# A change to a kernel

A Trainium2 kernel in raw Bass. Each change is traced through the code before it is run; then its result is given, and at the end why.

## The inputs

From the reference program:

~~~python
kernel_name = 'mk_xattn_ffn_d2_seqx_r8_ec6e37'
~~~

The reference program's inputs, by name, type and shape:

~~~text
x: float32 [4, 512, 128]
ctx_1024: float32 [4, 154, 128]
mask_BxS2_if0: int32 [4, 154]
L0_xattn_Wk: float32 [128, 128]
L0_xattn_bk: float32 [128]
L0_xattn_Wv: float32 [128, 128]
L0_xattn_bv: float32 [128]
L0_xattn_Wq: float32 [128, 128]
L0_xattn_bq: float32 [128]
L0_xattn_Woff: float32 [80, 128]
L0_xattn_boff: float32 [80]
L0_xattn_Wo: float32 [128, 128]
L0_xattn_bo: float32 [128]
L0_ffn_gate_w: float32 [32, 128]
L0_ffn_w1: float32 [32, 128, 96]
L0_ffn_w3: float32 [32, 128, 96]
L0_ffn_w2: float32 [32, 96, 128]
L0_ffn_e_bias: float32 [32]
L1_xattn_Wq: float32 [16, 128, 8]
L1_xattn_bq: float32 [16, 8]
L1_xattn_Wk: float32 [16, 128, 8]
L1_xattn_bk: float32 [16, 8]
L1_xattn_Wv: float32 [16, 128, 8]
L1_xattn_bv: float32 [16, 8]
L1_xattn_gamma: float32 [128]
L1_xattn_beta: float32 [128]
L1_ffn_gate_W: float32 [8, 128]
L1_ffn_W_gate: float32 [8, 512, 128]
L1_ffn_W_up: float32 [8, 512, 128]
L1_ffn_W_down: float32 [8, 128, 512]
~~~

## The kernel

This version passes the check below. Parts that the changes do not touch are left out, as marked.

~~~python
import math
from collections import namedtuple
from contextlib import ExitStack
import concourse.bass as bass
from concourse import mybir
F32 = mybir.dt.float32
F32R = mybir.dt.float32r
BF16 = mybir.dt.bfloat16
I32 = mybir.dt.int32
U32 = mybir.dt.uint32
ALU = mybir.AluOpType
ACT = mybir.ActivationFunctionType
AX_X = mybir.AxisListType.X
P = 128
B, S, D = 4, 512, 128
M = 154
H, HD = 16, 8
NK = 5
QT = S // P
GH = 4
NG = H // GH
# ... lines 22 to 30 left out
TOKENS = B * S
# ... lines 32 to 66 left out
XPAIRS, YPAIRS = 6, 3
KV_BANKS = (7, 6)
VALUE_BANKS = (5, 4)
GU_BANKS, ROWS_BANK = (1, 5), 3
TABLE_BANKS = (2, 4)
TABLE_PIECES = 6
TABLE_STEP = 63
EARLY_KEYS_STEP = ALL_STEPS + 2
KEYS_PAIR, VALUES_PAIR, TABLE_PAIR, BANDS_PAIR, SHARES_PAIR, ROWS_PAIR = 0, 1, 1, 9, 17, 20
TAIL_PAIRS = (18, 20, 22, 24)
FILLS_PAIR = 6
SCATTERS_EARLY = 8
GATHERS_PAIR, SUMS_PAIR = 35, 42
XB0, YB0 = 12, 6
SHIFTED = (0, 1, 7, 13, 19)
SCALED = [it for it in range(1, SINK - 1) if it + 1 not in SHIFTED]
K1 = 2
CHUNKS = F1D // P
TILES = K1 * TOKENS // P + E1 - 1
PAD_ROW = K1 * TOKENS
SCALED_RESULTS = tuple((b, (1,)) for b in range(B))
LANES_MADE = 4
GATHERED = [16 * K0 * B // 2] * QT + [0] * 2
XBUFS, YBUFS = 6, 3
PERIOD = 3 * NG
FRONT_FIRST, BACK_LAST = -11, 25
MAX_FIRST = -5
GATHER_FIRST, ADD_FIRST = -22, -14
Q_SLOTS = {-7: 0, -5: 1, -4: 2, -2: 3}
MAX_UNITS = []
for _g in range(NG):
    MAX_UNITS += [("max", _g, 0), ("max", _g, 1)]
    if _g >= 1:
        MAX_UNITS.append(("turn", _g - 1, 0))
# ... lines 101 to 106 stand in the diff
SIDE = {}
for _r in range(FRONT_FIRST, PERIOD * (B - 1) + BACK_LAST + 1):
    for _b in range(B):
        _q = _r - PERIOD * _b
        if _q in (3, 6, 9, 12):
            SIDE["ott", _b, _q // 3 - 1] = len(SIDE)
    for _b in range(B):
        _q = _r - PERIOD * _b
        if _q == -8:
            SIDE["xn2T", _b, 0] = len(SIDE)
        if _q in Q_SLOTS:
            SIDE["q", _b, Q_SLOTS[_q]] = len(SIDE)
        if _q == 23:
            SIDE["xn3T", _b, 0] = len(SIDE)
        if _q == 25:
            SIDE["cost", _b, 0] = len(SIDE)
SPLIT_SLOTS = [25 + n for n in range(10)] + [38 + n for n in range(5)]
EXPERT_LOADS = 8
LOAD_STEPS = [8 + 4 * n for n in range(EXPERT_LOADS)]
N_CONSTS, N_LATE = 16, 19
INDEX_STEP = 17
TABLE_IN_RANGE = "the tile table is made on the chip: row sums of tile counts bounded by the shapes, and an expert held to the last one"
Norm = namedtuple("Norm", "st mv log rstd shift")
_OUTS = [((B, S, D), "float32")]
class Steps:
    def __init__(self, eng, sem):
        self.eng, self.sem, self.n = eng, sem, 0
    def tick(self, ins):
        self.n += 1
        return ins.then_inc(self.sem, 1)
    def settle(self):
        if self.n:
            self.eng.wait_ge(self.sem, self.n)
    def link(self, ins):
        self.tick(ins)
        self.settle()
def seq_kernel(nc, a, out):
    ctx = ExitStack()
    with ctx:
# ... lines 146 to 149 left out
        PS = ctx.enter_context(nc.psum_tensor("PS", [P, 8, 512], F32))
        index = nc.dram_tensor("index", [2, HK, S], BF16).ap()
# ... lines 152 to 156 left out
        pcol = sb("pcol", [P, 10 + GH])
        jmask = sb("jmask", [P, GH])
        jmaskb = sb("jmaskb", [P, GH], BF16)
        locrow = sb("locrow", [HK, S])
# ... lines 161 to 176 left out
        bqk1 = sb("bqk1", [P, 2, NG])
        bmask = sb("bmask", [P, 2, NG])
# ... lines 179 to 213 left out
        xnT = ssb("xnT", [D, S])
        qT = ssb("qT", [D, S])
        dxf = ssb("dxf", [HK, S])
        ibf = ssb("ibf", [HK, S], BF16)
        v0 = ssb("v0", [HK, S])
        v1 = xn0[0:HK].rearrange("p t d -> p (t d)")
        vi = ssb("vi", [HK, S], I32)
# ... lines 221 to 223 left out
        oh = ssb("oh", [P, SLOTS_OH, GH + 1, S], BF16)
        gs = ssb("gs", [P, 2, S])
        mski = gs[0:HK].rearrange("p a s -> p (a s)")[:, 0:B * M].bitcast(I32).rearrange("p (b m) -> p b m", b=B)
        qhg = ssb("qhg", [P, 2, NG, QT, GH * HD])
        dxg = ssb("dxg", [P, 2, NG, NK, QT * GH])
        pk = ssb("pk", [P, NK, 2, QT * GH, HD])
        vv = ssb("vv", [P, 3, QT * GH, HD, NK, 2])
        first_tabs = [vv[:, i].rearrange("p q c k s -> p (q c k s)")[:, 0:S] for i in range(2)]
# ... lines 232 to 237 left out
        ctxT = ssb("ctxT", [D, S])
# ... lines 239 to 253 left out
        Kb2 = ksb("Kb2", [P, B, NG, P], F32R)
        V2d = ksb("V2d", [P, B, NG, P])
        V1 = ksb("V1", [P, B, NG * P])
        NMp = ksb("NMp", [P, 2, QT, P])
        ctailp = ksb("ctailp", [D, B, P])
        p_ctx = ExitStack()
        psb = lambda name, shape, dt=F32: sb(name, shape, dt, p_ctx)
        x0 = psb("x0", [P, XB0, D])
        xT0 = psb("xT0", [D, 2, 2 * P])
        s0 = psb("s0", [I0, 2, 2 * P])
        h0 = psb("h0", [I0, 2, 2 * P])
        y0 = psb("y0", [P, YB0, D])
        tabi1 = psb("tabi1", [1, 2, PART_TILES], I32)
        tsel = psb("tsel", [P, NT * K0 // PARTS, E0])
        apart = psb("apart", [P, 2968])
        tabi0 = psb("tabi0", [1, 2, PART_TILES], I32)
        apart1 = psb("apart1", [P, 80])
        ktmp = psb("ktmp", [P, 2 * B, NG // 2, M])
        khi = psb("khi", [P, 2 * B, NG // 2, M], F32R)
        tn = psb("tn", [P, 4, E0])
        tni = psb("tni", [P, E0], I32)
        tpast = psb("tpast", [P, 2, E0])
        ttab = psb("ttab", [P, 4])
        tsum = psb("tsum", [P, 2, 16 + E0])
        yskip = psb("yskip", [P, PARTS, E0])
        apart2 = psb("apart2", [P, 52])
        wgu0 = psb("wgu0", [D, 2, 2, 2 * I0])
        tabi = (tabi0, tabi1)
        w0 = psb("w0", [D, E0 * 2 * I0])
        wd0 = psb("wd0", [I0, E0 * D])
        p_ctx.close()
        a_ctx = kv_ctx
        asb = lambda name, shape, dt=F32: sb(name, shape, dt, a_ctx)
        qf = asb("qf", [P, 2, NG, S], F32R)
# ... lines 288 to 297 stand in the diff
        pnT = asb("pnT", [D, S])
        xn3T = asb("xn3T", [D, S])
        xn3 = xn1
        with ExitStack() as raw_ctx:
            wg1r = sb("wg1r", [D, E1 * F1D], F32, raw_ctx)
            wu1r = sb("wu1r", [D, E1 * F1D], F32, raw_ctx)
        wg1l = asb("wg1l", [D, E1 * F1D], F32R)
        wu1l = asb("wu1l", [D, E1 * F1D], F32R)
        a_ctx.close()
        top_ctx.close()
        f_ctx = ExitStack()
        fsb = lambda name, shape, dt=F32: sb(name, shape, dt, f_ctx)
        wg1h = fsb("wg1h", [D, E1 * F1D], F32R)
        wu1h = fsb("wu1h", [D, E1 * F1D], F32R)
        wd1 = fsb("wd1", [P, E1 * F1D])
        sR = fsb("sR", [P, NT, E1])
        sE = fsb("sE", [P, NT, E1])
        sG = fsb("sG", [P, NT, E1])
        sQ = fsb("sQ", [P, NT, E1])
        sT = fsb("sT", [P, NT, E1])
        srow = fsb("srow", [P, 4, NT])
        scol = fsb("scol", [P, 6, E1])
        smx = fsb("smx", [E1, 1])
        onesm = fsb("onesm", [P, P])
        keepm = fsb("keepm", [P, NT, E1])
        wdesc = fsb("wdesc", [P, E1])
        rbest = fsb("rbest", [P, 2, NT])
        pick = fsb("pick", [P, K1, NT, E1])
        pickb = fsb("pickb", [P, NT + 1, E1], BF16)
        tcnt = fsb("tcnt", [P, 2, E1])
        tcnti = fsb("tcnti", [P, E1], I32)
        tlow = fsb("tlow", [P, E1, E1])
        tend = fsb("tend", [P, E1])
        pose = fsb("pose", [P, K1, NT, E1])
        posi = fsb("posi", [P, 3, K1 * NT], I32)
        posf = fsb("posf", [P, 2, K1 * NT])
        tiles_of = fsb("tiles_of", [P, K1 * NT, 3, TILES], BF16)
        lane_of = fsb("lane_of", [P, K1 * NT, P], BF16)
        owner = fsb("owner", [1, TILES, E1])
        ownerf = fsb("ownerf", [1, 2, TILES])
        owneri = fsb("owneri", [1, TILES], I32)
        tabv = fsb("tabv", [P, 3, TILES])
        rowi = fsb("rowi", [P, TILES], I32)
        spare = fsb("spare", [P, TILES])
        tok = fsb("tok", [P, TILES], I32)
        dst = fsb("dst", [P, TILES], I32)
        xg = fsb("xg", [P, XBUFS, D])
        xgh = fsb("xgh", [D, 2, P], F32R)
        xgl = fsb("xgl", [D, 2, P], F32R)
        sg1 = fsb("sg1", [P, 2, F1D])
        h1 = fsb("h1", [P, 2, F1D])
        hT1 = fsb("hT1", [P, 2, F1D])
        yo = fsb("yo", [P, YBUFS, D])
        zb = fsb("zb", [P, B, K1, QT, D])
        f_ctx.close()
        names = """consts_in late_in experts0_in consts_made
            var0 rs0 shifts_ready xn0_ready bias_added tails prep_ps prep_read index_ready index_out tab_f tab_split tab_ready
            t2_ready oh_in0 oh_in1 oh_in2 oh_in3 oh_in4 oh_tail oh_main g_ps g_ev pt_ps pt_used vv_used sc_in sc_exp
            pkr_ready sc_raw peak_ready share_ready coef_ready vw_ready comb_done post_ps post_read var1 rs1 xn1_ready scored mask_ready rows_made
# ... lines 357 to 363 stand in the diff
            z_scaled z_in0 z_in1 z_in2 z_in3
            xg_ps xgh_ready xgl_ready gate_ps upp_ps sg1_ready h1_ready hT1_ps hT1_ready y1_ps yo_ready
            sk_row_in sk_row_exp sk_row_ln sk_part_max sk_col_max sk_col_spread sk_col_in sk_col_exp
            sk_part_sum sk_col_sum sk_col_ln sk_col_inv sk_ones""".split()
        assert len(names) == len(set(names))
        s = {n: sem(n) for n in names}
        block = ctx.enter_context(nc.Block())
        INV_SQRT = 1.0 / math.sqrt(HD)
        def prep_use(b, use):
            return len(PREP_USES) * b + PREP_USES.index(use)
        def prep_turn(b, use):
            return prep_use(b, use) if b else FIRST_TURNS.index(use)
        def prep_bank(b, use):
            return PS[:, 4 if b else FIRST_BANKS[use], :]
        def table_slots(b, first, second):
            return ((first if b else "tab1", "tab1", 1), (second if b else "tab0", "tab0", 0))
        def post_use(b, use):
            return len(POST_USES) * b + POST_USES.index(use)
        def steps():
            for g in range(ALL_STEPS + STEPS + POST_LAST + 1 - STEPS):
                yield g
        def parts(g):
            b, n = divmod(g, STEPS)
            preps = [(b + 1, n)] if b + 1 < B and n < PREP_SLOTS else []
            posts = [(b - d, part) for d in (2, 1) if 0 <= b - d < B - 1 for part in POST_SLOTS.get(n + STEPS * (d - 1), ())]
            return preps, posts
        @block.sync
        def _(sp):
            sp.dma_start(XR[:, 0:QT], a["x"][0:1].rearrange("a (t p) d -> p (a t) d", p=P)).then_inc(s["consts_in"], 16)
            consts = [(ident[:], a["ident"]), (wq0[:], a["wq0"]), (bq0[:], a["bq0"]), (bcol[:], a["bcol"]), (cx[:], a["cx"]),
                      (mski[:], a["mask"]),
                      (woff[:], a["woff"]), (pcol[:], a["pcol"]), (jmask[:], a["jmask"]), (locrow[:], a["locrow"]),
                      (wkv[:], a["wkv"]), (bkv[:], a["bkv"]), (vrow[:], a["vrow"]), (vtail[:], a["vtail"]),
                      (bkvp[:], a["bkvp"])]
            assert len(consts) + 1 == N_CONSTS
            for dst_, src in consts:
                sp.dma_start(dst_, src).then_inc(s["consts_in"], 16)
            late = [(XR[:, QT:], a["x"][1:].rearrange("a (t p) d -> p (a t) d", p=P)), (irow[:], a["irow"]), (upper[:], a["upper"]), (bo[:], a["bo"]), (wo[:], a["wo"]), (gw0[:], a["gw0"]),
                    (eb0[:], a["eb0"]), (ebase[:], a["ebase"]), (efill[:], a["ebase"]), (vtailp[:], a["vtailp"]), (lower[:], a["lower"]),
                    (wq1[:], a["wq1"]), (wk1[:], a["wk1"]), (wv1[:], a["wv1"]),
                    (bqk1[:], a["bqk1"]), (bv1[:], a["bv1"]), (gamma[:], a["gamma"]), (beta[:], a["beta"]), (gw1[:], a["gw1"])]
            assert len(late) == N_LATE
            for dst_, src in late:
                sp.dma_start(dst_, src).then_inc(s["late_in"], 16)
            sp.wait_ge(s["consts_made"], 2)
# ... lines 409 to 428 left out
            def spread(g):
# ... lines 430 to 436 left out
                sp.dma_start(oh[:, g % SLOTS_OH, 0:GH, :], rows.unsqueeze(0).to_broadcast([P, GH, S])).then_inc(landed, 16)
                sp.dma_start(oh[:, g % SLOTS_OH, GH, :], rows.unsqueeze(0).to_broadcast([P // GH, GH, S])).then_inc(landed, 16)
# ... lines 439 to 476 left out
            def store_rows(b):
# ... lines 478 to 480 left out
                sp.dma_start(xrows[b * S:(b + 1) * S].rearrange("(t p) d -> p t d", p=P), xn3[:, b % 2]).then_inc(s["xrows_out"], 16)
# ... lines 482 to 487 left out
            sp.wait_ge(s["ot_ps"], B * NG)
            sp.wait_ge(s["ot_ev"], B * NG)
# ... lines 490 to 502 left out
        def _(pool):
            pool.memset(nil[:], 0.0).then_inc(s["consts_made"], 1)
            pool.memset(T2[:], 0.0).then_inc(s["consts_made"], 1)
            pool.memset(rmask[:, QT, :], 0.0).then_inc(s["consts_made"], 1)
            pool.wait_ge(s["consts_in"], 16 * N_CONSTS)
            pool.tensor_copy(jmaskb[:], jmask[:]).then_inc(s["consts_made"], 1)
            c = Steps(pool, s["pool_step"])
            def prep(b, n):
                if n == 0:
                    for i in range(2):
                        if b:
                            pool.wait_ge(s["prep_ps"], prep_use(b - 1, "tab1") + 1)
                        src = cx[:, b, P + i:P + i + 32].unsqueeze(2).to_broadcast([D, 32, GH])
                        pool.tensor_copy(ctail[:, i, :].rearrange("p (r j) -> p r j", j=GH), src).then_inc(s["tails"], 1)
                if n == 3:
                    if b == 0:
                        pool.wait_ge(s["late_in"], 16 * N_LATE)
                        pool.tensor_copy(irowb[:], irow[:]).then_inc(s["consts_made"], 1)
                        pool.tensor_copy(upperb[:], upper[:]).then_inc(s["consts_made"], 1)
                        pool.memset(onesb[:], 1.0).then_inc(s["consts_made"], 1)
                        for i in range(2):
                            pool.tensor_scalar(bmask[:, i], bqk1[:, i], pcol[:, 3 + i:4 + i], None, ALU.mult).then_inc(s["consts_made"], 1)
# ... lines 525 to 557 left out
            def weigh_values(q, half, g):
# ... lines 559 to 562 left out
                w = coef[:, q % 2, mine].rearrange("p q k s -> p q (k s)").unsqueeze(2).to_broadcast([P, QT * GH // 2, HD, NK * 2])
# ... lines 564 to 594 left out
            for z in (V2d[:], NMp[:]):
# ... lines 596 to 651 left out
            def split_expert(n):
# ... lines 653 to 656 left out
                if n % 5 == 0:
                    pool.wait_ge(s["ot_ps"], NG * (n // 5 + 1))
# ... lines 659 to 668 left out
            def unit_reached(r):
                u, part = divmod(r, 3)
                pool.wait_ge(s[("s_b", "s_a", "ot_ps")[part]], u + 1)
# ... lines 672 to 705 left out
        def _(act):
            logs = Steps(act, s["act_step"])
            def deviation(nrm, x, n, ts=slice(0, QT)):
                act.wait_ge(s["var" + x], n)
                logs.link(act.activation(nrm.log[:, ts], nrm.mv[:, ts, 1], ACT.Ln, bias=pcol[:, 8 + GH:9 + GH]))
                act.activation(nrm.rstd[:, ts], nrm.log[:, ts], ACT.Exp, scale=-0.5).then_inc(s["rs" + x], 1)
            def norm_apply(nrm, src, to, b, use):
                act.wait_ge(s["shifts_ready"], SHIFT_USES.index((use, b)) + 1)
                for t in range(QT):
                    last = act.activation(to[:, t, :], src[:, t, :], ACT.Identity, bias=nrm.shift[:, t:t + 1], scale=nrm.rstd[:, t:t + 1])
                return last
            def prep(b, n):
# ... lines 718 to 726 left out
                if n == 4:
                    act.wait_ge(s["prep_ps"], prep_turn(b, "qT") + 1)
                    act.activation(qT[:], prep_bank(b, "qT"), ACT.Identity, bias=bcol[:, 0:1]).then_inc(s["prep_read"], 1)
                if n == 6:
                    act.wait_ge(s["prep_ps"], prep_turn(b, "off") + 1)
                    act.activation(v0[:], prep_bank(b, "off")[0:HK], ACT.Identity, bias=bcol[0:HK, 1:2]).then_inc(s["prep_read"], 1)
            def keys(i):
                act.wait_ge(s["k_ps"], i + 1)
                for j in range(2):
                    g = 2 * (i % 2) + j
                    src, bias = PS[:, KV_BANKS[i % 2], j * 256:j * 256 + M], bqk1[:, 1, g:g + 1]
                    act.activation(ktmp[:, i, j, :], src, ACT.Identity, bias=bias)
                    last = act.activation(khi[:, i, j, :], src, ACT.Identity, bias=bias)
                last.then_inc(s["k_ev"], 1)
            def spread_band(n):
# ... lines 742 to 744 left out
                act.mul(Kbd[:, b, gs_, j, 0:M], ktmp[:, i], pcol[:, 8 + j:9 + j]).then_inc(s["kbd_ready"], 1)
# ... lines 746 to 755 left out
            def post(b, n):
# ... lines 757 to 768 left out
                if n == 16:
                    act.wait_ge(s["post_ps"], post_use(b, "lg") + 1)
                    act.activation(rsc[:], PS[:, 3, 0:QT * E0].rearrange("p (t e) -> p t e", t=QT), ACT.Exp, scale=-1.0)\
                       .then_inc(s["post_read"], 1)
                    act.wait_ge(s["post_read"], post_use(b, "lg") + 1)
                    logs.link(act.activation(rsc[:], rsc[:], ACT.Ln, bias=pcol[:, 6:7]))
                    act.activation(rsc[:], rsc[:], ACT.Exp, scale=-1.0).then_inc(s["scored"], 1)
            def last_post():
# ... lines 777 to 791 left out
                for h, ts in enumerate(HALVES):
                    act.wait_ge(s["post_ps"], first + 6 + h + 1)
                    lg = PS[:, LG_BANKS[h], ts.start * E0:ts.stop * E0].rearrange("p (t e) -> p t e", e=E0)
                    logs.link(act.activation(rsc[:, ts], lg, ACT.Exp, scale=-1.0))
                    logs.link(act.activation(rsc[:, ts], rsc[:, ts], ACT.Ln, bias=pcol[:, 6:7]))
                    act.activation(rsc[:, ts], rsc[:, ts], ACT.Exp, scale=-1.0).then_inc(s["scored"], 1)
# ... lines 798 to 800 left out
            def tail_one_hot(g):
# ... lines 802 to 804 left out
                logs.link(act.activation(tail, tail, ACT.Abs, bias=pcol[:, 1:2], scale=-1.0))
                act.activation(tail, tail, ACT.Relu, bias=pcol[:, 6:7], scale=-1.0).then_inc(s["oh_tail"], 1)
# ... lines 807 to 812 left out
            for g in steps():
# ... lines 814 to 826 left out
                if g > NK and g % NK == 3 and g < ALL_STEPS + NK:
                    q = g // NK - 1
                    act.wait_ge(s["sc_in"], q + 1)
                    act.activation(ee[:], sc[:], ACT.Exp, scale=0.5 * INV_SQRT).then_inc(s["sc_exp"], 1)
# ... lines 831 to 850 left out
                act.wait_ge(s["zeros_made"], 1)
                for j in range(GH):
                    w = slice(32 * j, 32 * j + 32)
                    last = act.copy(V2d[w, b, :, w], bank[w].rearrange("p (g j c) -> p g j c", g=NG, j=GH)[:, :, j, :])
                last.then_inc(s["v_ev"], 1)
            copy_pair(0)
            for m in range(PAIRS + 2):
                if m + 1 < PAIRS:
                    copy_pair(m + 1)
                if m < PAIRS:
                    act.wait_ge(s["gu_ps"], m + 1)
                    if m >= 2:
                        act.wait_ge(s["h0_ready"], m - 1)
                    act.activation(s0[:, m % 2], PS[0:I0, GU_BANKS[m % 2], 0:2 * P], ACT.Silu).then_inc(s["s0_ready"], 1)
                if m >= 2:
                    u = m - 2
                    act.wait_ge(s["y0_ready"], u + 1)
                    part, v = divmod(u, PART_PAIRS)
                    act.dma_start(ys[part][2 * v * P:(2 * v + 2) * P].rearrange("(i p) d -> p i d", i=2),
                                  y0[:, 2 * (u % YPAIRS):2 * (u % YPAIRS) + 2, :]).then_inc(s["tile_out%d" % (u % YPAIRS)], 16)
                if m == KEYS_PAIR:
                    keys(7)
                if m == VALUES_PAIR:
                    values(3)
                if m >= FILLS_PAIR and (m - FILLS_PAIR) % 2 == 0 and (m - FILLS_PAIR) // 2 < (E0 - SP_FILLS) // FILLS_AT_ONCE:
                    if m == FILLS_PAIR:
                        act.wait_ge(s["tables_made"], 3)
                    fill_ends((m - FILLS_PAIR) // 2)
                if 0 <= m - BANDS_PAIR < 4 * B:
                    spread_band(m - BANDS_PAIR)
                if m in TAIL_PAIRS:
                    tail_values(TAIL_PAIRS.index(m))
            act.preload_act_table_set("natural_log_exp_and_others")
# ... lines 884 to 902 stand in the diff
                    if u >= 1:
                        act.wait_ge(s["ot_ps"], u)
                    act.wait_ge(s["s_b"], u + 1)
                    act.activation(Ex[:, 2:4, :], PS[:, 0:2, :], ACT.Exp, scale=INV_SQRT).then_inc(s["e_b"], 1)
                    act.wait_ge(s["s_c"], u + 1)
                    act.activation(Ex2[:], PS[:, 5, :], ACT.Exp, scale=INV_SQRT).then_inc(s["e_c"], 1)
                if part == 1:
                    act.wait_ge(s["s_a"], u + 1)
                    act.activation(Ex[:, 0:2, :], PS[:, 0:2, :], ACT.Exp, scale=INV_SQRT).then_inc(s["e_a"], 1)
                if part == 2:
                    act.wait_ge(s["ot_ps"], u + 1)
                    if u >= 1:
                        act.wait_ge(s["side_ps"], SIDE["ott", (u - 1) // NG, (u - 1) % NG] + 1)
                    act.copy(ots[:], PS[:, 5, :]).then_inc(s["ot_ev"], 1)
            for r in range(FRONT_FIRST, PERIOD * (B - 1) + BACK_LAST + 1):
                for b in range(B):
                    q = r - PERIOD * b
                    if 0 <= q < PERIOD:
                        exponentials(b, q // 3, q % 3)
                for b in range(B):
                    q = r - PERIOD * b
                    if q == -10:
                        deviation(NA, "0", B + b + 1)
                    if q == -8:
                        act.wait_ge(s["side_ps"], SIDE["xn2T", b, 0] + 1)
                        act.copy(pnT[:], PS[:, 4, :]).then_inc(s["side_read"], 1)
                    if q in Q_SLOTS:
                        query(b, Q_SLOTS[q])
                    if q == 15:
                        deviation(NB, "1", B + 1 + b + 1)
                    if q == 21:
                        deviation(NC, "3", b + 1)
                    if q == 23:
                        act.wait_ge(s["side_ps"], SIDE["xn3T", b, 0] + 1)
                        act.copy(xn3T[:], PS[:, 4, :]).then_inc(s["side_read"], 1)
# ... lines 938 to 958 left out
            act.activation(tiles_of[:, :, 1, :], tiles_of[:, :, 0, :], ACT.Identity, scale=pcol[:, 0:1]).then_inc(s["tiles_made"], 1)
# ... lines 960 to 990 left out
        def _(dve):
            dve.wait_ge(s["consts_in"], 16 * N_CONSTS)
            dve.wait_ge(s["consts_made"], 4)
            def norm_stats(c, nrm, src, var, done=0):
                for t in range(done, QT):
                    last = dve.bn_stats(nrm.st[:, t, :], src[:, t, :])
# ... lines 997 to 1000 left out
            def norm_apply(nrm, src, to, x, n):
                dve.wait_ge(s["rs" + x], n)
                for t in range(QT):
                    last = dve.tensor_scalar(to[:, t, :], src[:, t, :], nrm.mv[:, t, 0:1], nrm.rstd[:, t:t + 1], ALU.subtract, ALU.mult)
# ... lines 1005 to 1010 left out
            def prep(b, n):
# ... lines 1012 to 1017 left out
                if b == 0 and n == 5:
                    for i in range(B):
                        c.link(dve.tensor_copy(mskf[:], mski[:, i]))
                        c.link(dve.reduce_sum(len3[:, i, 0:1], mskf[:], AX_X))
# ... lines 1022 to 1026 left out
                if n == 9:
                    dve.wait_ge(s["prep_ps"], prep_turn(b, "qhg") + 1)
                    dve.tensor_tensor(qhg[:, b % 2].rearrange("p g t e -> p t g e"),
                                      prep_bank(b, "qhg").rearrange("p (t g e) -> p t g e", t=QT, g=NG),
                                      bq0[:].rearrange("p (g e) -> p g e", g=NG).unsqueeze(1).to_broadcast([P, QT, NG, GH * HD]),
                                      ALU.add).then_inc(s["prep_read"], 1)
                if n == 7:
                    dve.wait_ge(s["prep_read"], prep_use(b, "off") + 1)
                    c.link(dve.scalar_tensor_tensor(out=v0[:], in0=v0[:], scalar=pcol[0:HK, 2:3], in1=locrow[:], op0=ALU.add, op1=ALU.add))
# ... lines 1036 to 1052 left out
                for i, (at, use, ch) in enumerate(table_slots(b, 11, 13)):
                    if n == at:
# ... lines 1055 to 1064 left out
                        if b:
                            dve.sem_inc(s["prep_read"], 1)
                        elif use == "tab0":
                            dve.sem_inc(s["prep_read"], 2)
# ... lines 1069 to 1080 left out
            def post(b, n):
# ... lines 1082 to 1103 left out
                if n == 20:
                    with nc.allow_low_precision("sums of zeros and ones, at most one"):
                        dve.reduce_sum(rmask[:, 0:QT, :], roh[:].rearrange("p t k e -> p t e k"), AX_X).then_inc(s["mask_ready"], 1)
                if n == 21:
                    w = w0all[:, b * QT:(b + 1) * QT, :]
                    c.link(dve.tensor_tensor(rtmp[:], roh[:], rsc[:].unsqueeze(2).to_broadcast([P, QT, K0, E0]), ALU.mult))
                    c.link(dve.reduce_sum(w, rtmp[:], AX_X))
                    c.link(dve.reduce_sum(rsum[:, 0, :], w, AX_X))
                    c.link(dve.reciprocal(rsum[:, 1, :], rsum[:, 0, :]))
                    c.tick(dve.tensor_tensor(w, w, rsum[:, 1, :].unsqueeze(2).to_broadcast([P, QT, K0]), ALU.mult))
                if n == 23:
# ... lines 1115 to 1119 left out
                    dve.sem_inc(s["post_read"], 1)
# ... lines 1121 to 1124 left out
                    c.link(dve.reduce_sum(rowf[:, mine, :], rtmp[:], AX_X))
                    dve.tensor_copy(row0[:, mine, :], rowf[:, mine, :]).then_inc(s["rows_made"], 1)
                    c.tick(dve.tensor_copy(chosen[:, mine, :], rif[:, :, 0:K0]))
            def last_post():
# ... lines 1129 to 1161 left out
                def masks(ts):
                    with nc.allow_low_precision("sums of zeros and ones, at most one"):
                        dve.reduce_sum(rmask[:, ts, :], roh[:, ts].rearrange("p t k e -> p t e k"), AX_X).then_inc(s["mask_ready"], 1)
                def rows_of(h, ts):
# ... lines 1166 to 1170 left out
                    c.link(dve.reduce_sum(rowf[:, mine, :], rtmp[:, ts], AX_X))
# ... lines 1172 to 1182 left out
            def tile_table(part, n):
# ... lines 1184 to 1198 left out
                if n == 3:
                    c.tick(dve.tensor_copy(ends, sums[:, 16:]))
                    c.link(dve.tensor_scalar(tpast[:, 0, :], sums[:, 16:], pcol[:, 0:1], None, ALU.is_le))
                    c.link(dve.tensor_tensor(tpast[:, 1, :], tpast[:, 0, :], skip, ALU.mult))
                if n == 4:
                    c.tick(dve.reduce_sum(ttab[:, 3:4], tpast[:, 0, :], AX_X))
                    c.link(dve.reduce_sum(ttab[:, 0:1], tpast[:, 1, :], AX_X))
                    c.link(dve.tensor_tensor(ends, ends, ntile, ALU.subtract))
                if n == 5:
                    c.tick(dve.scalar_tensor_tensor(out=yskip[:, part], in0=ends, scalar=-float(P), in1=ebase[:, part], op0=ALU.mult, op1=ALU.add))
                    c.tick(dve.tensor_scalar(ttab[:, 1:2], ttab[:, 3:4], float(E0 - 1), None, ALU.min))
                    c.link(dve.scalar_tensor_tensor(out=ttab[:, 0:1], in0=pcol[:, 0:1], scalar=float(P), in1=ttab[:, 0:1], op0=ALU.mult, op1=ALU.add))
                    if part:
                        c.link(dve.tensor_scalar(ttab[:, 0:1], ttab[:, 0:1], float(part * PART_ROWS), None, ALU.add))
                    dve.sem_inc(s["table_ready"], 1)
# ... lines 1214 to 1217 left out
            def last_shares(n):
# ... lines 1219 to 1222 left out
                if n == 1:
                    c.link(dve.reduce_sum(w, rtmp[:], AX_X))
                if n == 2:
                    c.link(dve.reduce_sum(rsum[:, 0, :], w, AX_X))
                    c.link(dve.reciprocal(rsum[:, 1, :], rsum[:, 0, :]))
                    c.link(dve.tensor_tensor(w, w, rsum[:, 1, :].unsqueeze(2).to_broadcast([P, QT, K0]), ALU.mult))
            def products(points):
                return dve.reduce_sum(pkr[:, points].rearrange("p k s q -> p (k s q)"),
                                      pk[:, points].rearrange("p k s q c -> p (k s q) c"), AX_X)
            def peak(q):
                dve.wait_ge(s["sc_raw"], q + 1)
                dve.reduce_max(sm[:, 0, :], sc[:].rearrange("p k q -> p q k"), AX_X).then_inc(s["peak_ready"], 1)
            def share(q):
                dve.wait_ge(s["sc_exp"], q + 1)
                c.link(dve.reduce_sum(sm[:, 1, :], ee[:].rearrange("p k q -> p q k"), AX_X))
                dve.reciprocal(sm[:, 2, :], sm[:, 1, :]).then_inc(s["share_ready"], 1)
            def combine(q):
# ... lines 1240 to 1243 left out
                dve.reduce_sum(ctok[:, :, g * GH * HD:(g + 1) * GH * HD],
                               vv[:, q % 3].rearrange("p (t j) c k s -> p t (j c) (k s)", t=QT), AX_X).then_inc(s["comb_done"], 1)
            LAST = B * NG - 1
            def last_scores():
# ... lines 1248 to 1253 left out
                c.link(dve.reduce_max(sm[:, 0, :], sc[:].rearrange("p k q -> p q k"), AX_X))
                dve.tensor_tensor(sc[:], sc[:], sm[:, 0, :].unsqueeze(1).to_broadcast([P, NK, QT * GH]), ALU.subtract)\
                   .then_inc(s["sc_in"], 1)
            def last_combine():
# ... lines 1258 to 1260 left out
                c.link(dve.reduce_sum(sm[:, 1, :], ee[:].rearrange("p k q -> p q k"), AX_X))
# ... lines 1262 to 1267 left out
                for ts in HALVES:
                    mine = slice(ts.start * GH, ts.stop * GH)
                    w = coef[:, LAST % 2, mine].rearrange("p q k s -> p q (k s)").unsqueeze(2).to_broadcast([P, 2 * GH, HD, NK * 2])
                    v = vv[:, LAST % 3, mine].rearrange("p q c k s -> p q c (k s)")
                    c.link(dve.tensor_tensor(v, v, w, ALU.mult))
                    dve.reduce_sum(ctok[:, ts, g * GH * HD:(g + 1) * GH * HD],
                                   vv[:, LAST % 3, mine].rearrange("p (t j) c k s -> p t (j c) (k s)", j=GH), AX_X)\
# ... lines 1275 to 1277 left out
            def one_hot(g):
# ... lines 1279 to 1281 left out
                dve.tensor_scalar(main, main, pcol[:, 0:1], None, ALU.is_equal).then_inc(s["oh_main"], 1)
            for g in range(OH_LEAD):
                one_hot(g)
            for g in steps():
# ... lines 1286 to 1289 left out
                if 0 <= m < ALL_STEPS:
# ... lines 1291 to 1295 left out
                    dve.tensor_tensor(pk[:, k], pt[:, 0], qh.unsqueeze(1).to_broadcast([P, 2, QT * GH, HD]), ALU.mult)\
# ... lines 1297 to 1321 left out
            def key_bands(i):
                b, gs_ = i // 2, slice(i % 2 * 2, i % 2 * 2 + 2)
                band = lambda cols, n: pcol[:, 8:8 + n].unsqueeze(1).unsqueeze(3).to_broadcast([P, 2, n, cols])
                dve.wait_ge(s["k_ev"], i + 1)
                dve.scalar_tensor_tensor(out=ktmp[:, i], in0=khi[:, i].bitcast(F32), scalar=pcol[:, 4:5], in1=ktmp[:, i],
# ... lines 1327 to 1330 left out
            def result_rows(part, n):
# ... lines 1332 to 1338 left out
                if n == 2:
                    c.link(dve.reduce_sum(ids[:, mine], tsel[:], AX_X))
# ... lines 1341 to 1367 left out
                    dve.wait_ge(s["gu_ps"], m - 1)
                for i in range(2):
                    last = dve.tensor_copy(wgu0[:, m % 2, i], w0[:, bass.ds(expert[2 * m + i] * (2 * I0), 2 * I0)])
                last.then_inc(s["wgu0_ready"], 1)
            dve.wait_ge(s["experts0_in"], 32 * EXPERT_LOADS)
            expert = experts_of(0)
            copy_weights(0)
            for m in range(PAIRS + 1):
                if m + 1 < PAIRS:
                    copy_weights(m + 1)
                if m % 2 == 0 and m + 2 < PAIRS:
                    expert += experts_of(m + 2)
                if m < PAIRS:
                    dve.wait_ge(s["s0_ready"], m + 1)
                    if m >= 2:
                        dve.wait_ge(s["y0_ps"], m - 1)
                    dve.tensor_tensor(h0[:, m % 2], s0[:, m % 2], PS[0:I0, GU_BANKS[m % 2], 2 * P:4 * P], ALU.mult).then_inc(s["h0_ready"], 1)
                if m >= 1:
                    u = m - 1
                    dve.wait_ge(s["y0_ps"], u + 1)
                    if u >= YPAIRS:
                        dve.wait_ge(s["tile_out%d" % (u % YPAIRS)], 16 * (u // YPAIRS))
                    at = 2 * u % YB0
                    dve.tensor_copy(y0[:, at:at + 2, :], PS[:, ROWS_BANK, 0:2 * P].rearrange("p (i d) -> p i d", i=2)).then_inc(s["y0_ready"], 1)
                if 0 <= m - TABLE_PAIR < TABLE_PIECES:
                    tile_table(1, m - TABLE_PAIR)
                if m == TABLE_PAIR + TABLE_PIECES + 1:
                    tile_table(1, TABLE_PIECES)
                if 0 <= m - BANDS_PAIR + 1 < 2 * B:
                    key_bands(m - BANDS_PAIR + 1)
                if 0 <= m - SHARES_PAIR < 3:
                    last_shares(m - SHARES_PAIR)
                if 0 <= m - ROWS_PAIR < 3 * PARTS:
                    result_rows(*divmod(m - ROWS_PAIR, 3))
                if 0 <= m - SUMS_PAIR < QT * K0:
                    add_result(*divmod(m - SUMS_PAIR, K0))
            minus = pcol[:, 9 + GH:10 + GH].to_broadcast([P, QT])
            def maxima(b, j):
                for n, (kind, g, t) in enumerate(MAX_UNITS):
                    if n // 2 - 1 != j:
                        continue
                    u = N_MAX * b + n
                    bank = MAX_BANKS[u % 2]
                    dve.wait_ge(s["mx_ps"], u + 1)
                    if kind == "turn":
                        q = qf[:, b % 2, g, :]
# ... lines 1414 to 1440 stand in the diff
                    dve.wait_ge(s["x3_ready"], b - 1)
                pt = PS[:, 4, :].rearrange("p (t j c) -> p t j c", t=QT, j=GH)
                c.link(dve.reciprocal(rden[:], pt[:, :, :, HD]))
                av = att[:, b % 2, :, g * GH * HD:(g + 1) * GH * HD].rearrange("p t (j c) -> p t j c", j=GH)
                for t in range(QT):
                    last = dve.tensor_tensor(av[:, t], pt[:, t, :, 0:HD], rden[:, t, :].unsqueeze(2).to_broadcast([P, GH, HD]), ALU.mult)
                last.then_inc(s["side_read"], 1)
            for r in range(FRONT_FIRST, PERIOD * (B - 1) + BACK_LAST + 1):
                for b in range(B):
                    q = r - PERIOD * b
                    if q - 1 in Q_SLOTS:
                        split_query(b, Q_SLOTS[q - 1])
                for b in range(B):
                    q = r - PERIOD * b
                    if q in (3, 6, 9, 12):
                        outputs(b, q // 3 - 1)
                for b in range(B):
                    maxima(b, r - PERIOD * b - MAX_FIRST - 1)
                for b in reversed(range(B)):
                    q = r - PERIOD * b
                    rows = XR[:, b * QT:(b + 1) * QT]
                    if q == -11:
                        dve.wait_ge(s["x2_ready"], b + 1)
                        norm_stats(c, NA, rows, "var0", QT - 1 if b == 0 else 0)
                    if q == -9:
                        if b:
                            dve.wait_ge(s["side_read"], SIDE["xn2T", b - 1, 0] + 1)
                        norm_apply(NA, rows, xn2, "0", B + b + 1).then_inc(s["xn2_ready"], 1)
                    if q == 13:
                        dve.wait_ge(s["side_read"], SIDE["ott", b, NG - 1] + 1)
                        norm_stats(c, NB, att[:, b % 2], "var1")
                    if q == 16 and b == B - 1:
                        y = att[:, b % 2]
# ... lines 1474 to 1494 left out
                    if q == 25:
                        dve.wait_ge(s["side_ps"], SIDE["cost", b, 0] + 1)
                        dve.tensor_scalar(CST[:, b * QT:(b + 1) * QT, :], PS[:, 4, 0:QT * E1].rearrange("p (t e) -> p t e", t=QT),
                                          -20.0, None, ALU.mult).then_inc(s["side_read"], 1)
            dve.wait_ge(s["side_read"], len(SIDE))
# ... lines 1500 to 1503 left out
            c.tick(dve.tensor_scalar(spare[:], irow[:, 0:TILES], float(P), pcol[:, 5:6], ALU.mult, ALU.add))
# ... lines 1505 to 1510 left out
            for it in range(SINK):
                if it in SHIFTED:
# ... lines 1513 to 1515 left out
                    c.link(dve.reduce_max(m, sR[:], AX_X))
# ... lines 1517 to 1520 left out
                    if it == 0:
                        dve.reduce_max(scol[:, 0, :], sR[:].rearrange("p t e -> p e t"), AX_X).then_inc(s["sk_part_max"], 1)
                        dve.wait_ge(s["columns_turned"], 3)
                        dve.reduce_max(smx[:], PS[0:E1, 0, 0:P], AX_X).then_inc(s["sk_col_max"], 1)
                    dve.wait_ge(s["sk_row_exp"], SHIFTED.index(it) + 1)
                c.link(dve.reduce_sum(rowsum, sE[:], AX_X))
                if it == SINK - 1:
                    dve.sem_inc(s["sk_row_in"], 1)
# ... lines 1529 to 1538 left out
                dve.reduce_sum(scol[:, 5, :], sE[:].rearrange("p t e -> p e t"), AX_X).then_inc(s["sk_part_sum"], 1)
# ... lines 1540 to 1553 left out
            dve.sem_inc(s["sk_row_in"], 1)
# ... lines 1555 to 1558 left out
            for k in range(K1):
                c.link(dve.reduce_max(rbest[:, 0, :], left[:], AX_X))
                c.link(dve.tensor_tensor(sG[:], left[:], over_experts(rbest[:, 0, :]), ALU.is_equal))
                c.link(dve.tensor_tensor(sG[:], sG[:], desc, ALU.mult))
                c.link(dve.reduce_max(rbest[:, 1, :], sG[:], AX_X))
# ... lines 1564 to 1576 left out
            c.link(dve.reduce_sum(start, tlow[:], AX_X))
# ... lines 1578 to 1583 left out
            with nc.allow_low_precision("sums of one whole number and zeros"):
                c.link(dve.reduce_sum(posi[:, 0, :].rearrange("p (k t) -> p k t", k=K1), pose[:], AX_X))
# ... lines 1586 to 1608 left out
            c.link(dve.reduce_sum(ownerf[:, 0, :], owner[:], AX_X))
# ... lines 1610 to 1650 left out
        def _(pe):
# ... lines 1652 to 1715 left out
            def post(b, n):
# ... lines 1717 to 1740 left out
                if n == 22:
                    pe.wait_ge(s["mask_ready"], b + 1)
                    if b == 0:
                        pe.wait_ge(s["consts_made"], 7)
# ... lines 1745 to 1889 left out
                    for i in range(2):
                        last = pe.matmul(PS[:, ROWS_BANK, i * P:(i + 1) * P], h0[:, u % 2, i * P:(i + 1) * P],
                                         wd0[:, bass.ds(expert[2 * u + i] * D, D)], start=True, stop=True)
                    last.then_inc(s["y0_ps"], 1)
                if m == KEYS_PAIR:
                    keys(7)
                if m == VALUES_PAIR:
                    values(3)
                if m == TABLE_PAIR + TABLE_PIECES:
                    turn_table(1)
                if m in TAIL_PAIRS:
                    tail_values(TAIL_PAIRS.index(m))
            pe.wait_ge(s["xT0_ready"], PAIRS)
            pe.wait_ge(s["h0_ready"], PAIRS)
            pe.wait_ge(s["y0_ready"], PAIRS)
            def side(*use):
                if SIDE[use]:
                    pe.wait_ge(s["side_read"], SIDE[use])
            def maxima(b, j):
                for n, (kind, g, t) in enumerate(MAX_UNITS):
                    if n // 2 - 1 != j:
                        continue
                    u = N_MAX * b + n
                    bank = MAX_BANKS[u % 2]
                    if n == 0:
                        pe.wait_ge(s["key_sums"], 4 * B)
                        pe.wait_ge(s["kbd_ready"], 4 * B)
                    if u >= 2:
                        pe.wait_ge(s["mx_used"], u - 1)
                    elif u == 0:
                        pe.wait_ge(s["v_ev"], 2 * B)
                    if kind == "turn":
                        pe.wait_ge(s["nm_ready"], NG * b + g + 1)
# ... lines 1923 to 1932 stand in the diff
                                             start=True, stop=True)
                    last.then_inc(s["mx_ps"], 1)
            def turn_output(b, g):
                side("ott", b, g)
                pe.wait_ge(s["ot_ev"], NG * b + g + 1)
                for t in range(QT):
                    last = pe.transpose(PS[:, 4, t * P:(t + 1) * P], ots[:, t * P:(t + 1) * P], ident[:])
                last.then_inc(s["side_ps"], 1)
            def first_scores(b, g):
                pe.wait_ge(s["mx_used"], N_MAX * b + MAX_UNITS.index(("turn", g, 0)) + 1)
                for h in range(2, 4):
                    last = pe.matmul(PS[:, h - 2, :], Kbd[:, b, g, h, 0:P], qf[:, b % 2, g, :], start=True, stop=True)
                last.then_inc(s["s_b"], 1)
            def scores(b, g, part):
                u = NG * b + g
                q = qf[:, b % 2, g, :]
                if part == 0:
                    if u == 0:
                        first_scores(0, 0)
                        pe.wait_ge(s["zeros_made"], 4)
                    else:
                        pe.wait_ge(s["ot_ev"], u)
                    pe.matmul(PS[:, 5, :], Kb2[:, b, g, :], q, start=True, stop=True).then_inc(s["s_c"], 1)
                if part == 1:
                    pe.wait_ge(s["e_b"], u + 1)
                    for h in range(2):
                        last = pe.matmul(PS[:, h, :], Kbd[:, b, g, h, 0:P], q, start=True, stop=True)
                    last.then_inc(s["s_a"], 1)
                if part == 2:
                    pe.wait_ge(s["e_a"], u + 1)
                    if u + 1 < B * NG:
                        first_scores(*divmod(u + 1, NG))
                    pe.wait_ge(s["e_c"], u + 1)
# ... lines 1966 to 1969 left out
                    last.then_inc(s["ot_ps"], 1)
            for r in range(FRONT_FIRST, PERIOD * (B - 1) + BACK_LAST + 1):
# ... lines 1972 to 1981 left out
                for b in range(B):
# ... lines 1983 to 1989 left out
                    if q in Q_SLOTS:
                        g = Q_SLOTS[q]
                        side("q", b, g)
                        pe.wait_ge(s["side_read"], SIDE["xn2T", b, 0] + 1)
# ... lines 1994 to 2000 left out
                    if q == 25:
                        side("cost", b, 0)
                        pe.wait_ge(s["side_read"], SIDE["xn3T", b, 0] + 1)
# ... lines 2004 to 2016 left out
            pe.wait_ge(s["consts_made"], 7)
# ... lines 2018 to 2085 left out
def _layout(x, ctx_1024, mask_BxS2_if0, **w):
    import numpy as np
    f = np.float32
    def padded(m, slots, tail=()):
        fill = np.zeros(m.shape[:-1] + (32 - slots * HD,), f)
# ... lines 2091 to 2095 left out
    slot = (p % 32) // HD
# ... lines 2097 to 2107 left out
    a["pcol"] = pc
    a["jmask"] = (p[:, None] % GH == np.arange(GH)).astype(f)
    a["locrow"] = np.tile(np.arange(S, dtype=f), (HK, 1))
# ... lines 2111 to 2138 left out
    a["bqk1"] = np.stack([bq, bk], 1)
# ... lines 2140 to 2170 left out
~~~

## The check

Each version is built for the chip and then run in the instruction-level simulator with its race detector on. The run must end, and the outputs must be finite and agree with the reference within bounds. A version can fail by a data race, a semaphore race, a deadlock, NaN or inf, wrong values, a read of memory that it has not written, or a refusal by the build. The simulator fills memory that was never written with NaN and refuses most reads of bytes that still belong to an earlier tile.

## Change 1, to the kernel above

~~~diff
--- before.py
+++ after.py
@@ -101,6 +101,7 @@
     MAX_UNITS += [("max", _g, 2), ("max", _g, 3)]
 MAX_UNITS.append(("turn", NG - 1, 0))
 MAX_BANKS = (2, 6)
+NMX_COLUMN = S - QT * GH
 N_MAX = len(MAX_UNITS)
 def slots_of(r_of_batch):
     return [(b, r_of_batch - PERIOD * b) for b in range(B)]
@@ -288,10 +289,9 @@
         Ex = asb("Ex", [P, GH, S])
         yb = asb("yb", [P, 2, QT, K0, D])
         qhi = asb("qhi", [P, 2, S], F32R)
-        qtmp = asb("qtmp", [P, 2, S])
         Ex2 = asb("Ex2", [P, S])
         ots = asb("ots", [P, S])
-        nmx = asb("nmx", [P, QT, GH])
+        nmx = PS[:, MAX_BANKS[0] + 1, NMX_COLUMN:NMX_COLUMN + QT * GH].rearrange("p (t j) -> p t j", t=QT)
         rden = asb("rden", [P, QT, GH])
         att = asb("att", [P, 2, QT, D])
         xn2 = asb("xn2", [P, QT, D])
@@ -357,7 +357,7 @@
             tables_made fill_out last_fill_out last_rows_out fetched yrows_made table_ready columns_turned tile_in0 tile_in1 tile_in2 tile_in3 tile_in4 tile_in5
             x0_ps xT0_ready wgu0_ready gu_ps s0_ready h0_ready y0_ps y0_ready tile_out0 tile_out1 tile_out2
             zeros_made k_ps k_ev v_ps v_ev key_sums kbd_ready gathered0 gathered1 gathered2 gathered3 gathered4 gathered5 scattered0 scattered1 scattered2 x2_ready xn2_ready side_ps side_read
-            q_made mx_ps mx_used nm_ready s_a s_b s_c e_a e_b e_c ot_ps ot_ev
+            q_high q_made mx_ps mx_used nm_ready s_a s_b s_c e_a e_b e_c ot_ps ot_ev
             att_normed att_scaled beta_added x3_ready var3 rs3 xn3_ready xrows_out
             pool_step dve_step act_step x_sum out_in
             expert_in experts1_split picked ranked tiles_made lanes_made owners_made tile_table_ps tile_table_made
@@ -884,19 +884,12 @@
             def query(b, g):
                 u = NG * b + g
                 act.wait_ge(s["side_ps"], SIDE["q", b, g] + 1)
-                if b == 0:
-                    if g == 0:
-                        act.wait_ge(s["consts_made"], 9)
-                    else:
-                        act.wait_ge(s["side_read"], SIDE["q", 0, g - 1] + 1)
-                    act.activation(qhi[:, u % 2, :], PS[:, 4, :], ACT.Identity, bias=bmask[:, 0, g:g + 1], scale=pcol[:, 3:4])\
-                       .then_inc(s["q_made"], 1)
-                else:
-                    if u >= NG + 2:
-                        act.wait_ge(s["q_made"], u - 1)
-                    act.activation(qtmp[:, u % 2, :], PS[:, 4, :], ACT.Identity, bias=bqk1[:, 0, g:g + 1])
-                    act.activation(qhi[:, u % 2, :], PS[:, 4, :], ACT.Identity, bias=bmask[:, 0, g:g + 1], scale=pcol[:, 3:4])\
-                       .then_inc(s["side_read"], 1)
+                if u == 0:
+                    act.wait_ge(s["consts_made"], 9)
+                if u >= 2:
+                    act.wait_ge(s["q_made"], u - 1)
+                act.activation(qhi[:, u % 2, :], PS[:, 4, :], ACT.Identity, bias=bmask[:, 0, g:g + 1], scale=pcol[:, 3:4])\
+                   .then_inc(s["q_high"], 1)
             def exponentials(b, g, part):
                 u = NG * b + g
                 if part == 0:
@@ -1414,27 +1407,25 @@
                         dve.tensor_tensor(q, q.bitcast(F32), PS[:, bank, :], ALU.add).then_inc(s["mx_used"], 1)
                         continue
                     src = PS[:, bank:bank + 2, :].rearrange("p a (j m) -> p (a j) m", j=2)[:, :, 0:M]
-                    dve.reduce_max(nmx[:, t, :], src, AX_X).then_inc(s["mx_used"], 1)
+                    dve.reduce_max(nmx[:, t], src, AX_X).then_inc(s["mx_used"], 1)
                     if t == QT - 1:
                         dve.wait_ge(s["mx_used"], u + 1)
                         nm = NMp[:, g % 2].rearrange("p t (j c) -> p t j c", j=GH)
-                        c.link(dve.tensor_tensor(nm[:, :, :, 24].bitcast(F32R), nmx[:], minus.unsqueeze(2).to_broadcast([P, QT, GH]), ALU.mult))
-                        dve.tensor_tensor(nm[:, :, :, 25], nmx[:], nm[:, :, :, 24], ALU.add).then_inc(s["nm_ready"], 1)
+                        c.link(dve.tensor_tensor(nm[:, :, :, 24].bitcast(F32R), nmx, minus.unsqueeze(2).to_broadcast([P, QT, GH]), ALU.mult))
+                        dve.tensor_tensor(nm[:, :, :, 25], nmx, nm[:, :, :, 24], ALU.add).then_inc(s["nm_ready"], 1)
                         dve.wait_ge(s["nm_ready"], NG * b + g + 1)
             def split_query(b, g):
                 u = NG * b + g
-                if b == 0:
-                    dve.wait_ge(s["q_made"], g + 1)
-                    dve.scalar_tensor_tensor(out=qf[:, 0, g, :], in0=PS[:, 4, :], scalar=bqk1[:, 0, g:g + 1],
-                                             in1=qhi[:, u % 2, :].bitcast(F32), op0=ALU.add, op1=ALU.add).then_inc(s["side_read"], 1)
-                    return
-                dve.wait_ge(s["side_read"], SIDE["q", b, g] + 1)
+                dve.wait_ge(s["q_high"], u + 1)
                 if b == 1 and g == 0:
                     for j in range(YPAIRS):
                         dve.wait_ge(s["tile_out%d" % j], 16 * len(range(j, PAIRS, YPAIRS)))
                 if b >= 2:
                     dve.wait_ge(s["s_a"], NG * (b - 2) + g + 1)
-                dve.tensor_tensor(qf[:, b % 2, g, :], qtmp[:, u % 2, :], qhi[:, u % 2, :].bitcast(F32), ALU.add).then_inc(s["q_made"], 1)
+                dve.scalar_tensor_tensor(out=qf[:, b % 2, g, :], in0=PS[:, 4, :], scalar=bqk1[:, 0, g:g + 1],
+                                         in1=qhi[:, u % 2, :].bitcast(F32), op0=ALU.add, op1=ALU.add).then_inc(s["q_made"], 1)
+                dve.wait_ge(s["q_made"], u + 1)
+                dve.sem_inc(s["side_read"], 1)
             def outputs(b, g):
                 dve.wait_ge(s["side_ps"], SIDE["ott", b, g] + 1)
                 if g == 0 and b >= 2:
@@ -1923,10 +1914,7 @@
                         for t in range(QT):
                             last = pe.transpose(PS[:, bank, t * P:(t + 1) * P], NMp[:, g % 2, t, :], ident[:])
                     else:
-                        if b:
-                            pe.wait_ge(s["q_made"], NG * b + g + 1)
-                        else:
-                            pe.wait_ge(s["side_read"], SIDE["q", 0, g] + 1)
+                        pe.wait_ge(s["q_made"], NG * b + g + 1)
                         for i in range(2):
                             o = PS[:, bank + i, :].rearrange("p (j m) -> p j m", j=2)[:, :, 0:M]
                             last = pe.matmul(o, qf[:, b % 2, g, t * P:(t + 1) * P], Kbd[:, b, g, 2 * i:2 * i + 2, 0:M],
~~~

### Trace

1. The hunks, in the order of the diff.
 - Constant `NMX_COLUMN = S - QT * GH` = 512 - 16 = 496.
 - Buffers: `qtmp` is removed. `nmx` moves from SBUF to `PS[:, MAX_BANKS[0] + 1, 496:512]`, which is PSUM bank 3, seen as [P, 4, 4].
 - Semaphore `q_high` is added.
 - ACT `query`: one path for all batches, which writes `qhi[:, u % 2]` and ticks `q_high`.
 - DVE `maxima`: `reduce_max` writes `nmx[:, t]`, and two `tensor_tensor` read `nmx`.
 - DVE `split_query`: one path, which reads bank 4 and `qhi`, writes `qf`, ticks `q_made`, waits for it, then increments `side_read`.
 - PE `maxima`: it waits on `q_made` for every batch.

2. Shapes and legality of `nmx`. Columns 496:512 are 16 fp32 values, split as t=4, j=4. `nmx[:, t]` is [P, 4], and the source `[P, 4, 154]` reduced over X gives [P, 4]. The dtype is F32, so a VectorE write to PSUM has its 4-byte dtype. The two readers take `nmx` with `minus` (from `pcol`, SBUF) and with `nm[:, :, :, 24]` (SBUF). Each has one PSUM tensor input. All operands are legal.

3. Are the bytes of `nmx` overwritten by TensorE? A "max" unit writes `PS[:, bank + i, :]` as two halves of 256, columns 0:154 in each, so columns 0..153 and 256..409. A "turn" unit writes all 512 columns of `bank`, which is 2 or 6, never 3. So 496..511 of bank 3 keep their values through these writes. A matmul with `start=True` clears the bank's status bits, not its data. No byte overlap in the printed lines.

4. `q_high` and `qhi`. ACT for u waits `q_made >= u-1` when u >= 2. For u=2 that is 1, which means split 0 has finished with slot 0. For u=15 it is 14, so split 13 is done with slot 1. DVE for u waits `q_high >= u+1`, so it reads `qhi` after ACT has written it. It also reads bank 4 only after ACT has finished reading it, so the two engines do not meet on bank 4. The slots close.

5. `side_read` accounting. Each "q" use needs one increment. Formerly DVE gave it for b=0 and ACT for later batches; now DVE gives it once per call. The increment is a separate instruction, so can it fire before the read completes? `dve.wait_ge(s["q_made"], u + 1)` stands between, and `q_made` is attached to the reading instruction. PE holds each side use behind `side_read >= SIDE[use]`, so the increments of ACT and DVE stay serial.

6. Deadlock through the later split. For b>=1 the bank is now freed by DVE one step later: slot -4 is split at q=-3. At q=-3 of batch b, batch b-1 has q=9, and PE's "ott" turn there waits for that split. DVE runs `split_query` before `outputs` in a step, so the split does not stand behind that turn. Slot -7 splits at q=-6, with the previous batch at q=6, in the same order. Slots -5 and -2 split at -4 and -1 (8 and 11 for the previous batch), where there is no "ott". No cycle shows.

7. `qf` readers. PE waits `q_made >= NG*b + g + 1`. Slots of one batch come in order g = 0..3 and batches are 12 steps apart, so `q_made` rises in u order. The waits for `tile_out` at b=1 and `s_a` at b>=2 still precede the write. Closed.

8. Bank 3 in time. The first units are n=0,1,2,3 for g=0, t=0..3; banks alternate by `MAX_BANKS[u % 2]`:
 - u=0: PE writes banks 2, 3.
 - u=1: PE writes banks 6, 7.
 - u=2: PE writes banks 2, 3 after `pe.wait_ge(s["mx_used"], u - 1)`, that is `mx_used >= 1`.
 DVE for u=1 waits `mx_ps >= 2`, reads banks 6 and 7 and writes `nmx[:, 1]`. Before the change that output was SBUF, so the pair shared no bank. Now it is bank 3.
 Does anything order DVE's u=1 write with PE's u=2 matmul into bank 3 (i=1)? PE needs only unit 0's tick. DVE needs only `mx_ps >= 2`, which PE gave before unit 2. Both are released at about the same moment: DVE starts unit 1 straight after unit 0, and unit 0's tick is what releases PE. The side semaphore wait in the surrounding PE step is for the earlier split, not for unit 1. Neither wait orders the other.

9. The columns differ: DVE at 500..503, PE at 0..153 and 256..409. Does that excuse it? The Trainium skill's PSUM page states that a TensorE write and a VectorE access in the same bank and 32-partition quadrant at once are a collision even at disjoint columns, that the hardware does not arbitrate, and that a colliding VectorE write is mostly dropped. Both span all 128 partitions, so all four quadrants are shared. The suspicion stands.

10. Middle trip, u=3 (t=3). DVE writes `nmx[:, 3]`, ticks `mx_used` to 4, then the two `tensor_tensor` read `nmx` from bank 3. PE's unit 4 (g=1, t=0, banks 2, 3) needs only `mx_used >= 3`, which unit 2 gave. So PE may write bank 3 during DVE's write and both reads. For g=1, t=3 is n=8 with bank 2; PE's n=10 needs `mx_used >= 9`, given by the reduce of n=8 itself, while the two reads of `nmx` still follow. n=11 is a turn into bank 6, harmless to bank 3.

11. Last trip, b=3. g=3, t=3 is n=18, u=78, bank pair 2, 3; n=19 is a turn with bank 6. There DVE's reads of `nmx` meet no further max unit of the same batch. This does not help the earlier units, which repeat the overlap in every batch.

12. Same-engine order on DVE. Before the readers stands `dve.wait_ge(s["mx_used"], u + 1)`, which covers all four reduces, and after them the wait on `nm_ready` protects the next group's overwrite. So DVE alone is sound; only PE against DVE is open.

13. Weighing. The query rewrite closes in steps 4 to 7, and `nmx`'s bytes are safe by step 3. The fault met first is the bank-3 conflict of unit 1's `reduce_max` against unit 2's matmul: nothing orders the pair, and they are released together at the first opportunity, in batch 0. Wrong values could follow on the chip, but the detector should report the unordered bank access first. The forecast is a PSUM bank conflict. The one doubt is whether disjoint columns of a bank are treated as apart.

Verdict before the run: it fails with a data race (chance of passing: 8 in 100).

### Result

The version failed with a data race.

~~~text
PsumBankConflict: PSUM bank conflict (core 0): PE WRITE(PS) and the earlier DVE WRITE(PS) both use PSUM bank 3, partitions 0-31, and nothing orders them: the earlier instruction is DVE instruction #875 and engine PE is only synchronized with DVE instructions through #874.
Prior Instruction I-8291 : DVE TensorReduce wait:S[mx_ps]>=2 out=[dt.float32@PS_set+2036:[[4096, 128], [1, 4]]] in=[dt.float32@PS_set+3072:[[4096, 128], [256, 4], [1, 154]]] op=AluOpType.max axis=AxisListType.X  update:S[mx_used]++1
Current Instruction I-14014 :  PE Matmult out=[dt.float32@PS_set+1536:[[4096, 128], [256, 2], [1, 154]]] in=[dt.float32r@Kbd_set+320:[[10240, 128], [160, 2], [1, 154]], dt.float32r@qf_set+256:[[4096, 128], [1, 128]]] start_tensor_calc=True stop_tensor_calc=True tile_size=(128, 128) tile_position=(0, 0)  update:S[mx_ps]++1
~~~

## Trying a fix

Step 8 found it: DVE #875 is unit 1's `reduce_max` into bank 3; the PE Matmult is unit 2's i=1 half. Step 10's reads need the same cure. `nmx` must leave the banks; all eight are used here, so SBUF suits, without serialising PE behind DVE.

~~~diff
--- before.py
+++ after.py
@@ -102,5 +102,4 @@
 MAX_UNITS.append(("turn", NG - 1, 0))
 MAX_BANKS = (2, 6)
-NMX_COLUMN = S - QT * GH
 N_MAX = len(MAX_UNITS)
 def slots_of(r_of_batch):
@@ -292,5 +291,5 @@
         Ex2 = asb("Ex2", [P, S])
         ots = asb("ots", [P, S])
-        nmx = PS[:, MAX_BANKS[0] + 1, NMX_COLUMN:NMX_COLUMN + QT * GH].rearrange("p (t j) -> p t j", t=QT)
+        nmx = asb("nmx", [P, QT, GH])[:]
         rden = asb("rden", [P, QT, GH])
         att = asb("att", [P, 2, QT, D])
~~~

DVE's maxima and both readers of `nmx` now stay in SBUF, so PE's refill of banks 2 and 3 meets only reads that `mx_used` already orders. `qtmp` stays removed and the single query path stays. The 64 bytes of `nmx` fit within the 4096 freed. The remaining risk is that `Ex2` and later buffers sit lower over earlier or later phases' buffers, where left-out lines decide the order. A pass is likelier than not. Chance of passing: 71 in 100.

The patched version passed the check.

The run confirms the cure under the check; the patched version was not run on a chip. `nmx` lies in SBUF again, so no order between PE and DVE is added. That `nmx` "must leave the banks" is too strong: waits that order PE's matmuls into bank 3 with each access of `nmx` would also meet the rule, by holding PE behind DVE; that was not tried. Given up is only the PSUM place of `nmx`; the loss of `qtmp` and the single query path stay. They passed together with the patch, so the run proves neither hunk alone. The forecast's worry about lower buffers, a guess at left-out lines, did not come true in this run.

## Why change 1 failed

The rule is that accesses to one PSUM bank and quadrant by two different engines need an order, whatever their columns; here they are a DVE access and a TensorE write. Before the change `nmx` was `asb("nmx", ...)` in SBUF. DVE's `maxima` then touched no bank but those that its own unit reads, so the alternation of `MAX_BANKS`, with the waits on `mx_ps` and `mx_used`, was enough.

A run on a chip could go wrong: the Trainium skill's PSUM page says that such a pair, if the two overlap in time, raises an error, and that the colliding VectorE write is mostly dropped. Whether the two would overlap on a chip was not tried here.

The trace in hindsight. The forecast before the run was right, and step 8 decided it. The doubt in step 13 about disjoint columns is settled for this checker: it counts by bank and partitions. Step 8's remark on the "surrounding PE step" rests on left-out lines, though the message bears out that nothing orders the pair. Step 5's serial order also leans on left-out PE calls for the norms. Step 10 describes further overlaps and step 11 says that the overlap repeats in every batch; the message reports only the first pair, and the patched version removes the others too, since `nmx` is no longer in a bank. Its pass also agrees with steps 4 to 7, which found the query rewrite sound.

To carry over. When a scratch buffer moves into spare columns of a PSUM bank, check every access of another engine to that bank, matmuls included, against each access of the scratch: by the Trainium skill's PSUM page, disjoint columns do not keep two engines apart within a quadrant, so waits must order the new accesses too.
